# A change to a kernel

A Trainium2 kernel in raw Bass. Each change is traced through the code before it is run; then its result is given, and at the end why.

## The inputs

From the reference program:

~~~python
kernel_name = 'mk_seq_postln_d1_jaxref_r4_95c1f3'
~~~

The reference program's inputs, by name, type and shape:

~~~text
L0_attn_x: float32 [8, 1024, 256]
L0_attn_w_q: float32 [256, 256]
L0_attn_s_q: float32 []
L0_attn_b_q: float32 [256]
L0_attn_w_k: float32 [256, 256]
L0_attn_s_k: float32 []
L0_attn_b_k: float32 [256]
L0_attn_w_v: float32 [256, 256]
L0_attn_s_v: float32 []
L0_attn_b_v: float32 [256]
L0_attn_w_o: float32 [256, 256]
L0_attn_s_o: float32 []
L0_attn_b_o: float32 [256]
L0_ffn_w_gate: float32 [704, 256]
L0_ffn_w_up: float32 [704, 256]
L0_ffn_w_down: float32 [256, 704]
~~~

## The kernel

This version passes the check below. Parts that the changes do not touch are left out, as marked.

~~~python
import itertools
import math
from contextlib import ExitStack
from dataclasses import dataclass
from typing import Callable
import concourse.bass as bass
from concourse import mybir
F32 = mybir.dt.float32
F32R = mybir.dt.float32r
BF16 = mybir.dt.bfloat16
ALU = mybir.AluOpType
ACT = mybir.ActivationFunctionType
AX = mybir.AxisListType
P = 128
BANK = 512
NB, S, H = 8, 1024, 256
T = NB * S
NH, D = 16, 16
I = 704
BLK = 16
HC = H // P
GH = 4
NG = NH // GH
AV = 32
GP = GH // 2
HALF = P // 2
# ... lines 27 to 31 left out
KR = SLOTS * D
KM = KR + 2
SCORE_ORDER = (1, 3, 0, 2)
ALONE_ORDER = (1, 0, 3, 2)
RING = 3
PR = 3
PAIRS = 3
LOADS = 16 * 4 * SLOTS
NGR = NB * NG
READY = NGR - NG - 1
QH = S // BANK
SB = 16
MU = GH * (S // P)
AHEAD = 6
LEAD = 2 * AHEAD
BQ = 32
# ... lines 48 to 65 left out
class At:
    def __init__(self, r, k, unroll):
        self.r, self.k, self.u = r, k, unroll
    def plus(self, d):
        return At(self.r, self.k + d, self.u)
    def lin(self, a, c=0):
        return a * self.k + c if self.r is None else self.r * (a * self.u) + (a * self.k + c)
    def slot(self, n):
        return self.k % n
    def turn(self, n, a, c=0):
        if self.r is None:
            return a * (self.k // n) + c
        return self.r * (a * (self.u // n)) + (a * (self.k // n) + c)
    def ok(self, n):
        return self.r is not None or 0 <= self.k < n
# ... lines 81 to 89 left out
def wait(eng, sem, n):
    if isinstance(n, int):
        if n > 0:
            eng.wait_ge(sem, n)
    else:
        assert n.min_val > 0
        eng.wait_ge(sem, n)
class Chain:
    def __init__(self, eng, sem, per_step, i):
        self.eng, self.sem, self.n, self.per, self.i = eng, sem, 0, per_step, i
# ... lines 100 to 105 left out
def max_tile_at(u):
    return u % 2, (u // 2) % GP, u // GH
def max_column(u):
    half, pair, t = max_tile_at(u)
    return (half * GP + pair) * (S // P) + t
class MaximaOut:
    def __init__(self, turned_rows, mrow, turned, parted, arrived):
        self.turned_rows, self.mrow, self.turned, self.parted, self.arrived = turned_rows, mrow, turned, parted, arrived
    def turn(self, nc, dve, negmax, i):
        wait(dve, self.parted, i.lin(2))
        nc.vector.transpose(self.turned_rows[:, :], negmax[:, i.slot(RING)]).then_inc(self.turned, 1)
    def part(self, nc, pool, i):
        pool.wait_ge(self.turned, i.lin(1, 1))
        wait(pool, self.arrived, i.lin(ARRIVED))
# ... lines 120 to 123 left out
    def into_stack(self, sp, qs, i):
        sp.wait_ge(self.parted, i.lin(2, 2))
        for part in range(2):
            rows = qs[KR + part:P:HALF, i.slot(RING)].bitcast(F32).rearrange("a j (t b q) -> a (j t) b q", b=P // BQ,
                                                                             q=BQ)
            for b in range(P // BQ):
                sp.dma_start(rows[:, :, b, :], self.mrow[b * BQ:(b + 1) * BQ, part].bitcast(F32)
                             ).then_inc(self.arrived, 16)
def build(nc, x, w_q, s_q, b_q, w_k, s_k, b_k, w_v, s_v, b_v, w_o, s_o, b_o, w_gate, w_up, w_down, out):
    x_tok = x.rearrange("b s h -> (b s) h")
    out_tok = out.rearrange("b s h -> (b s) h")
    qk_dram = nc.dram_tensor("qk_parts", [2, 2, NB, H, S], F32, kind="Internal").ap()
# ... lines 136 to 138 left out
    with ExitStack() as ctx:
        sb = lambda name, shape, dt=F32: ctx.enter_context(nc.sbuf_tensor(name, shape, dt))
        sem = lambda name: ctx.enter_context(nc.semaphore(name))
        local = lambda inner: lambda name, shape, dt=F32: inner.enter_context(nc.sbuf_tensor(name, shape, dt))
        ps = ctx.enter_context(nc.psum_tensor("ps", [P, 8, BANK], F32))
        ident = sb("ident", [P, P])
        wT = sb("wT", [P, 2, HC, H])
        s_all = sb("s_all", [P, 4])
        b_col = sb("b_col", [P, 2, HC])
        b_row = sb("b_row", [P, 2, H])
        amax_w = sb("amax_w", [P, 3, 8 * H // BLK])
        rcp_w = sb("rcp_w", [P, 3, 8 * H // BLK])
        numbers = sb("numbers", [P, 4])
        qs = sb("qs", [P, RING, GP, S], F32R)
# ... lines 153 to 158 stand in the diff
        sums = sb("sums", [GH * SB, QH, BANK // SB])
        maxima_out = MaximaOut(turned_rows, mrow, sem("mrow_turned"), sem("mrow_parted"), sem("mrow_in"))
        qk_stored = [sem(f"qk_stored{j}") for j in range(2)]
        craw_ready = sem("craw_ready")
        craw_stored = [sem(f"craw_stored{j}") for j in range(QH)]
        rden_ready = sem("rden_ready")
        rden_stored = sem("rden_stored")
# ... lines 166 to 168 left out
        qk_consts_in = [sem(f"qk_consts_in{j}") for j in range(2)]
        vo_consts_in = sem("vo_consts_in")
        ffn_w_in = [sem(f"ffn_w_in{j}") for j in range(3)]
        qk_float = sem("qk_float")
        v_ready = sem("v_ready")
        wt_psum = sem("wt_psum")
        wt_ready = sem("wt_ready")
        wt_split = sem("wt_split")
        scales_done = sem("scales_done")
        with ExitStack() as inner:
            sbi = local(inner)
# ... lines 180 to 186 stand in the diff
        wguT = sb("wguT", [P, 2, HC, 2 * I], F32R)
        wdT = sb("wdT", [P, (I + P - 1) // P, H])
        buffers = feed_buffers(sb)
        room = sb("room", [P, PR * GH * BANK])
        fq = sb("fq", [P, 3 * 4 * H])
        wd = sb("wd", [P, HC, I])
        spare = sb("spare", [P, 1])
        third = feed(nc, sem, room, fq, buffers, x_tok, ctx_dram, rden_dram, out_tok, ps, ident, wT, s_all, b_row,
                     wguT, wd, wdT, wt_psum, wt_ready, wt_split, numbers, sums, craw_ready, craw_stored, rden_ready, rden_stored,
                     ready_dram, pairs, pair_in, passing_stored)
# ... lines 197 to 203 stand in the diff
            @block.sync
            def _(sp):
                first.sync(sp)
                second.sync(sp)
                third.sync(sp, range(TILES_RUN))
            @block.gpsimd
            def _(pool):
                first.gpsimd(pool)
                second.gpsimd(pool)
                third.gpsimd(pool, range(TILES_RUN))
            @block.tensor
            def _(pe):
                first.tensor(pe)
                second.tensor(pe)
                third.tensor(pe, range(FILL, TILES_RUN))
            @block.scalar
            def _(act):
                first.scalar(act)
                second.scalar(act)
                third.scalar(act, range(FILL, TILES_RUN))
            @block.vector
            def _(dve):
                first.vector(dve)
# ... lines 227 to 233 stand in the diff
    MAX_FROM = S // C + 3
    MAX_PER = 4
    TURN = MAX_FROM + MU // MAX_PER
    LAST = NTILES - S // P
    MX, QK, VV = 2, 4, 6
    w_nat = (vals[:, LAST:].rearrange("p t h d -> p (t h d)")[:, 0:4 * HC * H]
             .rearrange("p (m c h) -> p m c h", m=4, c=HC))
    xh = qs[:, 2].rearrange("p j n -> p (j n)").rearrange("p (s c n) -> p s c n", s=2, c=HC)
    wqk = sb("wqk", [P, 2, 2, HC, H], F32R)
    xin = sb("xin", [P, 2, TJ, H])
    xT = sb("xT", [P, 2, HC, C])
    xl = sb("xl", [P, 2, HC, C], F32R)
    qf = sb("qf", [P, 2, C])
# ... lines 247 to 253 stand in the diff
    v_ones = sem("v_ones")
    wT_psum = sem("wT_psum")
    wT_ready = sem("wT_ready")
    w_split = sem("w_split")
    x_in = [sem(f"x_in{j}") for j in range(2)]
    xT_psum = sem("xT_psum")
    xT_ready = sem("xT_ready")
# ... lines 261 to 263 left out
    qk_split = sem("qk_split")
    ones_ready = sem("ones_ready")
    v_psum = sem("v_psum")
    max_psum = sem("max_psum0")
    max_read = sem("max_read0")
    max_whole = sem("max_whole0")
    def w_bank(m):
        return (MX, MX + 1, VV, MX)[m]
    def units(i):
        first = (i.k - MAX_FROM) * MAX_PER
        if i.k < MAX_FROM:
            return [None] * MAX_PER
        return [u if u < MU + LEAD else None for u in range(first, first + MAX_PER)]
    def unit_at(u):
        group, n = divmod(u, MU)
# ... lines 279 to 285 left out
    def chunks():
        return (At(None, k, 2) for k in range(NCH))
# ... lines 288 to 290 left out
    def sync(sp):
# ... lines 292 to 294 left out
        load_chunk(sp, At(None, 0, 2))
        load_weights(1)
        load_weights(2)
        load_chunk(sp, At(None, 1, 2))
        load_weights(3)
        def first_groups(i):
            for group, first in ((0, S // C), (1, TURN - 4)):
                if i.k == first:
                    for n in range(S // C):
                        sp.wait_ge(qk_stored[n], 64)
# ... lines 305 to 308 left out
        def stage_weights(job):
            if job is None:
                return
            wait(sp, scales_done, 3 * job)
# ... lines 313 to 316 left out
        for i in chunks():
# ... lines 318 to 321 left out
            for m in range(4):
                sp.wait_ge(qk_split, i.lin(4, m + 1))
                half = qk_dram[m // 2].rearrange("t b (c p) n -> b c p t n", p=P)
                half = half[bass.ds(i.turn(2, 1), 1), m % 2, :, :, i.slot(2) * C:(i.slot(2) + 1) * C]
                sp.dma_start(half.rearrange("b p t n -> (b p) t n"),
                             parts[:, i.slot(2), m].bitcast(F32)).then_inc(qk_stored[i.slot(2)], 16)
    def gpsimd(pool):
# ... lines 329 to 332 left out
        for m in range(2):
            pool.dma_start(s_all[:, m:m + 1], ss[m].partition_broadcast(P)).then_inc(qk_consts_in[m], 16)
            pool.dma_start(b_col[:, m], bs[m].rearrange("(c p) -> p c", p=P),
                           allow_slow_non_contiguous=True).then_inc(qk_consts_in[m], 16)
        for m in range(2, 4):
            pool.dma_start(s_all[:, m:m + 1], ss[m].partition_broadcast(P)).then_inc(vo_consts_in, 16)
            pool.dma_start(b_row[:, m - 2], bs[m].partition_broadcast(P)).then_inc(vo_consts_in, 16)
# ... lines 340 to 345 left out
        for half in range(2):
            top = half * HALF
            nc.gpsimd.memset(ks[top + P // 4:top + HALF, :, :, :].bitcast(F32), 1.0).then_inc(ones_ready, 1)
# ... lines 349 to 352 left out
    def tensor(pe):
        def weights_by_input(m):
# ... lines 355 to 357 left out
            for c in range(HC):
                for o in range(HC):
                    last = nc.tensor.transpose(ps[:, w_bank(m), c * H + o * P:c * H + (o + 1) * P],
                                               w_nat[:, m, o, c * P:(c + 1) * P], ident[:, :])
            last.then_inc(wT_psum, 1)
        def transpose_x(i):
            pe.wait_ge(x_in[i.slot(2)], i.turn(2, 16, 16))
            wait(pe, xT_ready, i.lin(1))
            for c in range(HC):
                for j in range(TJ):
                    last = nc.tensor.transpose(ps[:, c, j * P:(j + 1) * P],
                                               xin[:, i.slot(2), j, c * P:(c + 1) * P], ident[:, :])
            last.then_inc(xT_psum, 1)
        def max_unit(i, k):
# ... lines 372 to 374 left out
            group, t, pair, bank = unit_at(u)
            if u % MU == 0:
                pe.wait_ge(stack_in[group], LOADS)
            wait(pe, max_read, u)
            for half in range(2):
                rows = slice(half * HALF, half * HALF + KR)
                last = nc.tensor.matmul(ps[:, MX + half, :], qs[rows, group, pair, t * P:(t + 1) * P],
                                        ks[rows, group, pair, bank * BANK:(bank + 1) * BANK],
                                        start=True, stop=True)
            last.then_inc(max_psum, 1)
        def queries_and_keys(i, m):
            wait(pe, qk_float, i.lin(4, m - 1))
            for n, (a, b) in enumerate(PROJECTED):
# ... lines 388 to 390 left out
                for c in range(HC):
                    last = nc.tensor.matmul(ps[:, QK + m % 2, :], wqk[:, a, m // 2, c, (m % 2) * P:(m % 2 + 1) * P],
                                            x_half[:, i.slot(2), c, :], start=n == 0 and c == 0,
                                            stop=n == len(PROJECTED) - 1 and c == HC - 1)
            last.then_inc(qk_psum, 1)
        def values(i, j):
            if j % 2 == 0:
                wait(pe, v_ready, i.lin(2, j // 2 - 1))
            for c in range(HC):
                last = nc.tensor.matmul(ps[:, VV + j // 2, (j % 2) * H:(j % 2 + 1) * H],
                                        xT[:, i.slot(2), c, j * P:(j + 1) * P], wT[:, 0, c, :],
                                        start=c == 0, stop=c == HC - 1)
            if j % 2 == 1:
                last.then_inc(v_psum, 1)
# ... lines 405 to 439 left out
        pe.wait_ge(max_read, MU + LEAD)
        pe.wait_ge(v_ones, 2)
    def scalar(act):
        def copy_xT(i):
# ... lines 444 to 446 left out
            wait(act, v_psum, i.lin(2, -2))
# ... lines 448 to 454 left out
        def copy_qk(i, m):
            act.wait_ge(qk_psum, i.lin(4, m + 1))
            wait(act, qk_split, i.lin(4, m - 1))
# ... lines 458 to 460 left out
            nc.scalar.activation(parts[:, i.slot(2), m, 0], ps[:, QK + m % 2, :], ACT.Identity,
                                 bias=b_col[:, m // 2, m % 2:m % 2 + 1],
                                 scale=s_all[:, m // 2:m // 2 + 1]).then_inc(qk_float, 1)
# ... lines 464 to 467 left out
        for i in chunks():
# ... lines 469 to 472 left out
            wait(act, qk_stored[i.slot(2)], i.turn(2, 64))
            if i.k == 0:
                act.wait_ge(qk_consts_in[0], 32)
            copy_qk(i, 0)
            copy_qk(i, 1)
            if i.k == 0:
                copy_xT(i.plus(1))
                act.wait_ge(qk_consts_in[1], 32)
            copy_qk(i, 2)
            copy_qk(i, 3)
    def vector(dve):
        def take_max(i, k):
            u = units(i)[k]
            if u is not None:
                group, t, pair, bank = unit_at(u)
                dve.wait_ge(max_psum, u + 1)
                both = halfmax[:, group, bank].rearrange("p (a n) -> p a n", a=2)
                nc.vector.tensor_reduce(both[:, :, pair * (S // P) + t:pair * (S // P) + t + 1], ps[:, MX:MX + 2, :],
                                        AX.X, ALU.max, negate=True).then_inc(max_read, 1)
        def whole_max(group, tiles, done):
            whole, first, second = (a.rearrange("p (h t) -> p h t", t=S // P)[:, :, 0:tiles]
                                    for a in (negmax[:, group], halfmax[:, group, 0], halfmax[:, group, 1]))
            dve.wait_ge(max_read, done)
            nc.vector.tensor_tensor(whole, first, second, ALU.min).then_inc(max_whole, 1)
# ... lines 497 to 504 left out
        def split_qk(i, m):
            p = parts[:, i.slot(2), m]
            dve.wait_ge(qk_float, i.lin(4, m + 1))
            nc.vector.tensor_tensor(p[:, 1], qf[:, m % 2], p[:, 0].bitcast(F32),
                                    ALU.subtract).then_inc(qk_split, 1)
        def weight_scales(job):
# ... lines 511 to 515 left out
            nc.vector.tensor_reduce(amax_w[0:np_, job, 0:nb], w, AX.X, ALU.max,
                                    apply_absolute_value=True).then_inc(scales_done, 1)
            dve.wait_ge(scales_done, 3 * job + 1)
            nc.vector.tensor_scalar(amax_w[0:np_, job, 0:nb], amax_w[0:np_, job, 0:nb], 1.0 / 6.0, 1e-12,
                                    ALU.mult, ALU.max).then_inc(scales_done, 1)
            dve.wait_ge(scales_done, 3 * job + 2)
            nc.vector.reciprocal(rcp_w[0:np_, job, 0:nb], amax_w[0:np_, job, 0:nb]).then_inc(scales_done, 1)
        def values(i, n):
            dve.wait_ge(v_psum, i.lin(2, n + 1))
            for j in (2 * n, 2 * n + 1):
                last = nc.vector.scalar_tensor_tensor(
                    out=vals[:, i.k * TJ + j, :, 0:D],
                    in0=ps[:, VV + n, (j % 2) * H:(j % 2 + 1) * H].rearrange("p (h d) -> p h d", d=D),
                    scalar=s_all[:, 2:3], in1=b_row[:, 0].rearrange("p (h d) -> p h d", d=D),
                    op0=ALU.mult, op1=ALU.add)
            last.then_inc(v_ready, 1)
# ... lines 532 to 534 left out
        for i in chunks():
            if i.k == TURN:
                dve.wait_ge(max_whole, 1)
# ... lines 538 to 544 left out
            if i.k == 0:
                split_x(i.plus(1))
                dve.wait_ge(vo_consts_in, 64)
                dve.wait_ge(wT_psum, 3)
            if i.k == NTILES // TJ - S // C:
                dve.wait_ge(wT_psum, 4)
            values(i, 0)
# ... lines 552 to 554 left out
            if i.k == TURN - 1:
                whole_max(0, S // P, MU)
            split_qk(i, 3)
            values(i, 1)
            weight_scales(scale_job(i.plus(-1)))
        whole_max(1, LEAD // GH, MU + LEAD)
# ... lines 561 to 566 left out
def invert_sums(nc, dve, i, sums, craw_stored, rden_ready):
    for qh in range(QH):
        dve.wait_ge(craw_stored[qh], i.lin(32, 32))
    nc.vector.reciprocal(sums[:, :, :], sums[:, :, :]).then_inc(rden_ready, 1)
def store_rden(sp, i, rden_dram, sums, rden_ready, rden_stored):
    sp.wait_ge(rden_ready, i.lin(1, 1))
    n = i.lin(1)
    for qh in range(QH):
        dst = rden_dram[bass.ds((n % NG) * GH, GH), bass.ds((n // NG) * S + qh * BANK, BANK)]
        sp.dma_start(dst.rearrange("h (s n) -> h s n", s=SB), sums[:, qh]).then_inc(rden_stored, 16)
# ... lines 577 to 590 left out
def load_stack(eng, i, side, j, qk_dram, stack, stack_in):
    n = i.slot(RING)
    groups = qk_dram[side].rearrange("t b (g j a d) n -> t (b g) a d j n", d=D, a=2, j=GP)
    part = (PARTS_Q, PARTS_K)[side][j]
    for half in range(2):
        src = groups[part, bass.ds(i.lin(1), 1), half].rearrange("x d j n -> (x d) j n")
        at = half * HALF + j * D
        eng.dma_start(stack[at:at + D, n].bitcast(F32), src).then_inc(stack_in[n], 16)
def load_stacks(eng, i, qk_dram, qs, ks, stack_in):
    for side, stack in enumerate((qs, ks)):
# ... lines 601 to 607 stand in the diff
    ST = QH * KT
    SRING = 3
    MX, SC, PV = 0, 4, 7
    WB = I // 8
    FQ_PER_GROUP = 8
    FQ_STEPS = 6 * (2 * len(MIDS) + 5)
    prob = room[:, :].rearrange("p (r h n) -> p r h n", r=PR, h=GH)
# ... lines 615 to 620 stand in the diff
    fq_chain = sem("fq_chain")
    passing_in = sem("passing_in")
    passing_ready = sem("passing_ready")
    def projections_done(eng):
        for j in range(2):
            eng.wait_ge(qk_stored[j], 64 * (T // BANK // 2))
        eng.wait_ge(v_ready, 2 * (T // BANK))
    BARE = (NGR - 1) * ST - AHEAD
    BARE_BANKS = (0, 2, 3, 4)
    WT = 5
    PIECES = 2
    FILL_PE = {(NGR - 1) * ST + 2: (1, 0), (NGR - 1) * ST + 3: (1, 1),
               (NGR - 1) * ST + 6: (2, 0), (NGR - 1) * ST + 7: (2, 1)}
    FILL_ACT = {(NGR - 1) * ST + 6: (1, 1), (NGR - 1) * ST + 8: (2, 2), (NGR - 1) * ST + 11: (2, 1)}
    TURNS = NGR * ST // KT - 4
# ... lines 636 to 642 stand in the diff
        for tile in range(NGR * ST * GH):
            if len(pv) <= TURNS and tile == turn_tile(len(pv) - 1):
                ring[tile % SRING], taken = pv[-1], ring[tile % SRING]
                pv.append(taken)
# ... lines 647 to 656 stand in the diff
        return ALONE_ORDER if paired(i, s) else SCORE_ORDER
    def score_bank(i, s, n):
        if paired(i, s):
            return BARE_BANKS[((number(i, s) - BARE - 1) * GH + n) % len(BARE_BANKS)]
        return score_banks[number(i, s) * GH + n]
    def prob_slot(i, s):
        return (i.k * ST + s) % PR
    def scores_due(i, s, n):
        return s * GH + n - (len(BARE_BANKS) if paired(i, s) else SRING) + 1
    def items():
        for g in range(1, NGR):
# ... lines 668 to 673 stand in the diff
        if s < ST - AHEAD:
            return i.plus(1), 2 * (s + AHEAD)
        return i.plus(2), 2 * (s - (ST - AHEAD))
    def sync(sp):
        projections_done(sp)
        def store(i, qh):
            sp.wait_ge(craw_ready, i.lin(QH, qh + 1))
            n = i.lin(1)
            sp.dma_start(ctx_dram[bass.ds(n % NG, 1), :, bass.ds((n // NG) * S + qh * BANK, BANK)]
                         .rearrange("a p n -> (a p) n"), craw[:, qh]).then_inc(craw_stored[qh], 16)
            if qh == 0:
                wait(sp, rden_stored, i.lin(16 * QH))
            sp.dma_start(sums[:, qh], craw[D:P:AV, qh, :].rearrange("h (s n) -> h s n", s=SB)
                         ).then_inc(craw_stored[qh], 16)
        def load_passing(p):
            done = (p // (NG) + 1) * NG
            for qh in range(QH):
                sp.wait_ge(craw_stored[qh], 32 * done)
            sp.wait_ge(rden_stored, 16 * QH * done)
            wait(sp, passing_stored, 16 * p)
# ... lines 694 to 698 left out
        for i in groups():
            if i.ok(NGR - 2):
                wait(sp, pv_done, i.lin(ST))
                load_stacks(sp, i.plus(2), qk_dram, qs, ks, stack_in)
            if i.k == 0:
                for j in range(2):
                    sp.dma_start(wgu[:, j], ffn_ws[j].rearrange("(j p) h -> p j h", p=WB)).then_inc(ffn_w_in[j], 16)
                sp.dma_start(wd[:, :, :], ffn_ws[2].rearrange("(c p) i -> p c i", p=P)).then_inc(ffn_w_in[2], 16)
            if i.plus(-1).ok(NGR):
                store_rden(sp, i.plus(-1), rden_dram, sums, rden_ready, rden_stored)
            if i.plus(-NG - 1).ok(READY):
                store_passing(i.k - NG - 1)
            if i.ok(NGR):
                store(i, 0)
            if i.plus(-NG).ok(READY):
                load_passing(i.k - NG)
            if i.ok(NGR - 1):
                maxima_out.into_stack(sp, qs, i.plus(1))
            if i.k == NGR - 3:
                sp.wait_ge(passing_stored, 16 * PAIRS)
                for p in range(PAIRS):
                    load_ready(sp, p, ready_dram, pairs, pair_in)
# ... lines 721 to 737 stand in the diff
                pe.wait_ge(maxima_out.arrived, i.lin(ARRIVED, ARRIVED))
            wait(pe, prob_ready, i.lin(ST * GH, scores_due(i, s, n)))
            ended = number(i, s) // KT - 1
# ... lines 741 to 747 stand in the diff
            qh, kt = divmod(s, KT)
            pair, half = divmod(score_order(i, s)[n], 2)
            rows = slice(half * HALF, half * HALF + KM)
            nc.tensor.matmul(ps[:, score_bank(i, s, n), :],
# ... lines 752 to 771 stand in the diff
                        pe.wait_ge(prob_ready, turn_tile(row(i, s) - 1) - SRING + 1)
                    else:
                        wait(pe, craw_ready, i.lin(QH, qh))
                if i.k == 0 and s == 0:
                    pe.wait_ge(v_ready, 2 * (T // BANK))
# ... lines 777 to 785 stand in the diff
            if not 0 <= u < 2 * HC:
                return
            m, c = divmod(u, HC)
            if n == 0:
                pe.wait_ge(fq_chain, FQ_STEPS)
            if piece == 0:
                wait(pe, wt_split, u)
            for j in range(4 * piece, 4 * piece + 4):
                last = nc.tensor.transpose(ps[:, WT + j // 4, (j % 4) * WB:(j % 4 + 1) * WB],
# ... lines 795 to 829 stand in the diff
            for n in tiles:
                act.wait_ge(score_psum, i.lin(ST * GH, s * GH + n + 1))
                nc.scalar.activation(prob[:, prob_slot(i, s), score_order(i, s)[n], :],
                                     ps[:, score_bank(i, s, n), :],
                                     ACT.Exp, scale=float(D) ** -0.5).then_inc(prob_ready, 1)
        def copy_values(i, qh):
            act.wait_ge(pv_done, i.lin(ST, (qh + 1) * KT))
            wait(act, craw_stored[qh], i.lin(32))
            nc.scalar.activation(craw[:, qh], ps[:, value_banks[i.k * QH + qh], :], ACT.Copy).then_inc(craw_ready, 1)
        for i in groups():
            for s in range(ST):
# ... lines 841 to 848 stand in the diff
                    copy_values(before, qh)
                if j.ok(NGR):
                    exps(j, t, range(first, GH))
                if number(i, s) == NGR * ST - 1:
                    nc.scalar.activation(spare[:, :], numbers[:, 0:1], ACT.Silu)
                if number(i, s) in FILL_ACT:
                    k, lag = FILL_ACT[number(i, s)]
# ... lines 856 to 861 stand in the diff
            across = ps[:, WT:WT + 2, 0:4 * WB]
            high, low = (wguT[:, part, c, m * I:(m + 1) * I].rearrange("p (b n) -> p b n", b=2)
                         for part in range(2))
            nc.vector.tensor_copy(high, across).then_inc(wt_ready, 1)
            dve.wait_ge(wt_ready, u + 1)
            nc.vector.tensor_tensor(low, across, high.bitcast(F32), ALU.subtract).then_inc(wt_split, 1)
        for i in groups():
            if i.k < 0:
                continue
            for s in range(ST):
                if i.k == NGR - 1 and s == 4:
                    for u in range(2 * HC):
                        weights_across(u)
# ... lines 875 to 890 stand in the diff
        group = [1]
        def link(ins):
            n[0] += 1
            ins.then_inc(fq_chain, 1)
            pool.wait_ge(fq_chain, n[0])
            if n[0] % FQ_PER_GROUP == 0:
                next_maxima()
        def pass_pair(p):
# ... lines 899 to 901 left out
            for j in range(2):
                last = nc.gpsimd.tensor_tensor(passing[:, 1, j], passing[:, 1, j], b_row[:, 1], ALU.add)
            last.then_inc(passing_ready, 1)
        def next_maxima():
            maxima_out.part(nc, pool, At(None, group[0], RING))
# ... lines 907 to 911 left out
        pool.wait_ge(scales_done, 9)
        for job in range(3):
            pool.wait_ge(ffn_w_in[job], 16)
        for job, half in itertools.product(range(3), range(2)):
            w, np_, nb = ffn_weight_jobs(wgu, wd)[job]
            nb = nb // 2
            blocks = slice(half * nb, (half + 1) * nb)
            w = w[:, blocks]
            norm, mag, tmp = (f[0:np_, 0:nb * BLK].rearrange("p (n e) -> p n e", e=BLK) for f in fq)
            rcp = rcp_w[0:np_, job, blocks].unsqueeze(2).to_broadcast([np_, nb, BLK])
            scale = amax_w[0:np_, job, blocks].unsqueeze(2).to_broadcast([np_, nb, BLK])
# ... lines 923 to 934 left out
        while group[0] < NGR:
            next_maxima()
    return Programs(sync, gpsimd, tensor, scalar, vector)
def feed_buffers(sb):
    IC = (I + P - 1) // P
    NBX, NBH = H // BLK, I // BLK
# ... lines 941 to 948 left out
    blocks = sb("blocks", [P, 2, 3, NBH + NBX])
# ... lines 950 to 955 left out
def feed(nc, sem, room, first_room, buffers, x_tok, ctx_dram, rden_dram, out_tok, ps, ident, wT, s_all, b_row, wguT, wd, wdT,
# ... lines 957 to 959 left out
    IC = (I + P - 1) // P
    DN, WO, HT, GU = (0, 7), 1, 2, 4
    U = 7
    NBX, NBH = H // BLK, I // BLK
# ... lines 964 to 974 left out
    (stats, mv, rstd, centre, bend_of_x, bend_of_h, xm, xqT, blocks, hm, hg, hq, hT, fin) = buffers
# ... lines 976 to 993 left out
    second = lambda t: 1 + t.slot(2)
    x_across = ps[:, HT + 1, H:2 * H]
    def due(eng, name, n):
        wait(eng, sems[name], min(n, NT) if isinstance(n, int) else n)
    def each(ks):
        return (At(None, k, U) for k in ks)
    def sync(sp, ks):
        def load(t):
# ... lines 1002 to 1009 left out
            else:
                if p == READY:
                    for qh in range(QH):
                        sp.wait_ge(craw_stored[qh], 32 * NGR)
                    sp.wait_ge(rden_stored, 16 * QH * NGR)
# ... lines 1015 to 1037 left out
    def tensor(pe, ks, cs=range(HC)):
        def output_projection(t):
            pair, half = t.k // 2, t.k % 2
            if 0 in cs:
                if t.k < RAW:
                    pe.wait_ge(pair_in[pair % PAIRS], pair_loads(pair))
# ... lines 1044 to 1046 left out
            for c in cs:
                last = nc.tensor.matmul(ps[:, WO, 0:H], pairs[:, pair % PAIRS, 0, c, half * P:(half + 1) * P], wT[:, 1, c, :],
                                        start=c == 0, stop=c == HC - 1)
            if HC - 1 in cs:
                last.then_inc(sems["wo_psum"], 1)
        def gate_and_up(t):
            due(pe, "xqT_ready", t.lin(1, 1))
            due(pe, "h_made", t.lin(1))
            for n0 in range(0, 2 * I, BANK):
                n1 = min(n0 + BANK, 2 * I)
                for n, (a, b) in enumerate(PRODUCTS):
                    for c in range(HC):
                        last = nc.tensor.matmul(ps[:, GU + n0 // BANK, 0:n1 - n0], xqT[:, a, c, :],
                                                wguT[:, b, c, n0:n1], start=n == 0 and c == 0,
                                                stop=n == len(PRODUCTS) - 1 and c == HC - 1)
                if n0 < I <= n1:
                    last.then_inc(sems["gate_psum"], 1)
            last.then_inc(sems["up_psum"], 1)
        def h_by_width(t):
            due(pe, "hq_ready", t.lin(1, 1))
            for c in (4, 5, 0, 1, 2, 3):
                rows, columns = across(t, c)
                last = nc.tensor.transpose(ps[rows, HT + c // 4, (c % 4) * P:(c % 4 + 1) * P],
                                           hq[:, columns], ident[:, :])
                if c in (3, IC - 1):
                    last.then_inc(sems["hT_psum"], 1)
        def wd_across(n):
            pe.wait_ge(wt_ready, 2 * HC + n)
            for c in (2 * n, 2 * n + 1):
                for tile in range(1 if c < IC - 1 else 2):
                    rows, columns = across(At(None, tile, U), c)
                    if tile == 1:
                        pe.wait_ge(craw_ready, QH * NGR)
                    for o in range(HC):
                        last = nc.tensor.transpose(
                            ps[rows, DN[tile], (c % 2) * H + o * P:(c % 2) * H + (o + 1) * P],
                            wd[:, o, columns], ident[:, :])
            last.then_inc(wt_psum, 1)
        def down(t):
            due(pe, "z_used", t.lin(1, -1))
            if t.k == 0:
                pe.wait_ge(wt_ready, 2 * HC + IC // 2)
            for c in (4, 0, 1, 2, 3):
                if c in (4, 0):
                    pe.wait_ge(sems["hT_ready"], t.lin(2, 1 if c == 4 else 2))
                last = nc.tensor.matmul(ps[:, DN[t.slot(2)], 0:H], hT[:, c, :], wdT[:, c, :],
                                        start=c == 4, stop=False)
            last.then_inc(sems["dn_read"], 1)
            if t.slot(2) == 0 and t.k < NT - 2:
                return
            for tile in (t.plus(-1), t) if t.k < NT - 2 else (t,):
                rows = part_of(tile, IC - 1)
                nc.tensor.matmul(ps[:, DN[tile.slot(2)], 0:H], hT[rows, IC - 1, :], wdT[rows, IC - 1, :],
                                 start=False, stop=True).then_inc(sems["dn_psum"], 1)
        def x1_by_width(t):
# ... lines 1102 to 1104 left out
            for c in range(HC):
                last = nc.tensor.transpose(x_across[:, c * P:(c + 1) * P], xq[:, c * P:(c + 1) * P],
# ... lines 1107 to 1116 left out
    def scalar(act, ks, lags=range(10)):
# ... lines 1118 to 1141 left out
        def copy_hT(t):
# ... lines 1143 to 1146 left out
            rows = part_of(t, IC - 1)
# ... lines 1148 to 1170 left out
        def copy_wd(n):
            act.wait_ge(wt_psum, 2 * HC + n + 1)
            whole = min(2, IC - 1 - 2 * n)
            last = nc.scalar.activation(wdT[:, 2 * n:2 * n + whole, :],
                                        ps[:, DN[0], 0:whole * H].rearrange("p (c o) -> p c o", o=H), ACT.Copy)
            for tile in range(0 if whole == 2 else 2):
                rows = part_of(At(None, tile, U), IC - 1)
                last = nc.scalar.activation(wdT[rows, IC - 1, :], ps[rows, DN[tile], H:2 * H], ACT.Copy)
# ... lines 1179 to 1191 left out
    def vector(dve, ks):
# ... lines 1193 to 1220 left out
        for i in each(ks):
# ... lines 1222 to 1236 left out
            if on1:
                due(dve, "wo_psum", t1.lin(1, 1))
                pair, half = t1.k // 2, t1.k % 2
# ... lines 1240 to 1304 left out
    def gpsimd(pool, ks):
# ... lines 1306 to 1311 left out
        for i in each(ks):
            if RAW <= i.k < NT:
                pair, half = i.k // 2, i.k % 2
# ... lines 1315 to 1368 left out
~~~

## The check

Each version is built for the chip and then run in the instruction-level simulator with its race detector on. The run must end, and the outputs must be finite and agree with the reference within bounds. A version can fail by a data race, a semaphore race, a deadlock, NaN or inf, wrong values, a read of memory that it has not written, or a refusal by the build. The simulator fills memory that was never written with NaN and refuses most reads of bytes that still belong to an earlier tile.

## Change 1, to the kernel above

~~~diff
--- before.py
+++ after.py
@@ -153,6 +153,7 @@
         ks = sb("ks", [P, RING, GP, S], F32R)
         stack_in = [sem(f"stack_in{j}") for j in range(RING)]
         negmax = sb("negmax", [P, RING, MU])
+        halfmax = sb("halfmax", [P, 2, QH, MU])
         turned_rows = sb("turned_rows", [P, MU])
         mrow = sb("mrow", [P, 2, MU], F32R)
         craw = sb("craw", [P, QH, BANK])
@@ -180,7 +181,7 @@
             vals = sbi("vals", [P, NTILES, NH, DV])
             first = project(nc, sbi, sem, x_tok, (w_q, w_k, w_v, w_o), (s_q, s_k, s_v, s_o), (b_q, b_k, b_v, b_o),
                             (w_gate, w_up, w_down), amax_w, rcp_w, scales_done, qk_dram, vals, ps, ident, wT, s_all, b_col, b_row, numbers, weights_in, qk_consts_in,
-                            vo_consts_in, qs, ks, stack_in, negmax, maxima_out, qk_stored, qk_float,
+                            vo_consts_in, qs, ks, stack_in, negmax, halfmax, maxima_out, qk_stored, qk_float,
                             v_ready)
         passing = sb("passing", [P, 3, HC, 2 * P])
         pairs = sb("pairs", [P, PAIRS, 3, HC, 2 * P])
@@ -197,7 +198,7 @@
         with ExitStack() as inner:
             second = attend(nc, local(inner), sem, room, qk_dram, vals, ctx_dram, rden_dram, ps, ident,
                             (w_gate, w_up, w_down), amax_w, rcp_w, scales_done, ffn_w_in, wguT, wdT, qs, ks, stack_in,
-                            negmax, maxima_out, qk_stored, qk_float, v_ready, wt_ready, wt_split, craw, sums,
+                            negmax, halfmax, maxima_out, qk_stored, qk_float, v_ready, wt_ready, wt_split, craw, sums,
                             craw_ready, craw_stored, rden_ready, rden_stored, x_tok, ready_dram, passing, pairs, pair_in, passing_stored, b_row,
                             [fq[:, j * 4 * H:(j + 1) * 4 * H] for j in range(3)], wd, wt_psum, numbers, spare, third)
         with nc.Block() as block:
@@ -227,7 +228,7 @@
                 second.vector(dve)
                 third.vector(dve, range(FILL, TILES_RUN))
 def project(nc, sb, sem, x_tok, ws, ss, bs, ffn_ws, amax_w, rcp_w, scales_done, qk_dram, vals, ps, ident, wT, s_all, b_col, b_row, numbers, weights_in,
-            qk_consts_in, vo_consts_in, qs, ks, stack_in, negmax, maxima_out, qk_stored, qk_float, v_ready):
+            qk_consts_in, vo_consts_in, qs, ks, stack_in, negmax, halfmax, maxima_out, qk_stored, qk_float, v_ready):
     C = BANK
     NCH = T // C
     TJ = C // P
@@ -247,7 +248,6 @@
     parts = sb("parts", [P, 2, 4, 2, C], F32R)
     stage = sb("stage", [P, 8 * H])
     stage_in = sem("stage_in")
-    halfmax = sb("halfmax", [P, 2, 2, MU])
     ident_zero = sem("ident_zero")
     ident_ready = sem("ident_ready")
     numbers_ready = sem("numbers_ready")
@@ -601,7 +601,7 @@
         for j in range(len(PARTS_Q)):
             load_stack(eng, i, side, j, qk_dram, stack, stack_in)
 def attend(nc, sb, sem, room, qk_dram, vals, ctx_dram, rden_dram, ps, ident, ffn_ws, amax_w, rcp_w,
-           scales_done, ffn_w_in, wguT, wdT, qs, ks, stack_in, negmax, maxima_out, qk_stored, qk_float, v_ready, wt_ready, wt_split, craw, sums,
+           scales_done, ffn_w_in, wguT, wdT, qs, ks, stack_in, negmax, halfmax, maxima_out, qk_stored, qk_float, v_ready, wt_ready, wt_split, craw, sums,
            craw_ready, craw_stored, rden_ready, rden_stored, x_tok, ready_dram, passing, pairs, pair_in, passing_stored, b_row, fq, wd,
            wt_psum, numbers, spare, fill):
     KT = S // P
@@ -615,6 +615,7 @@
     wgu = sb("wgu", [WB, 2, 8, H])
     max_psum = sem("max_psum")
     max_read = sem("max_read")
+    max_whole = sem("max_whole")
     score_psum = sem("score_psum")
     prob_ready = sem("prob_ready")
     pv_done = sem("pv_done")
@@ -636,7 +637,7 @@
     def number(i, s):
         return i.k * ST + s
     def turn_tile(row):
-        return ((row + 1) * KT + 2) * GH + 2
+        return ((row + 1) * KT + 2) * GH
     def bank_table():
         ring, pv = [SC + n for n in range(SRING)], [PV]
         table = []
@@ -647,10 +648,20 @@
             table.append(ring[tile % SRING])
         return table, pv + [pv[-1]] * (NGR * ST // KT - len(pv))
     score_banks, value_banks = bank_table()
+    LAG = 6
+    QUARTER = BANK // GH
+    def blocks():
+        tile, quarter, last = 0, 0, GH * (BARE + 1)
+        while tile < last:
+            tiles = range(tile, min(tile + (2 if tile % (KT * GH) == LAG else 3), last))
+            tile = tiles.stop
+            end = GH * (BARE - 1) if tile == last else max(0, min(tile - LAG, GH * (BARE - 1)))
+            yield tiles, range(quarter, end)
+            quarter = end
+    def step_at(step):
+        return At(None, step // ST, RING), step % ST
     def row(i, s):
         return number(i, s) // KT
-    def turns(i, s):
-        return row(i, s) < TURNS
     def paired(i, s):
         return number(i, s) > BARE
     def score_order(i, s):
@@ -668,6 +679,8 @@
             for u in range(LEAD if g == 1 else 0, MU):
                 yield g, u
     item = {which: n for n, which in enumerate(items())}
+    def max_number(i, u, bank):
+        return QH * item[i.k, u] + bank
     def groups():
         return (At(None, k, RING) for k in range(-1, NGR))
     def maxima(i, s):
@@ -721,17 +734,16 @@
             if i.ok(NGR):
                 store(i, 1)
     def tensor(pe):
-        def max_due(i, u):
-            if u == 0:
+        def max_bank(i, u, bank):
+            if u == 0 and bank == 0:
                 pe.wait_ge(stack_in[i.slot(RING)], i.turn(RING, LOADS, LOADS))
-            wait(pe, max_read, item[i.k, u] - 1)
-        def max_bank(i, u, bank):
+            wait(pe, max_read, max_number(i, u, bank) - 3)
             half, pair, t = max_tile_at(u)
             rows = slice(half * HALF, half * HALF + KR)
-            return nc.tensor.matmul(ps[:, MX + 2 * (item[i.k, u] % 2) + bank, :],
-                                    qs[rows, i.slot(RING), pair, t * P:(t + 1) * P],
-                                    ks[rows, i.slot(RING), pair, bank * BANK:(bank + 1) * BANK],
-                                    start=True, stop=True)
+            nc.tensor.matmul(ps[:, MX + max_number(i, u, bank) % 4, :],
+                             qs[rows, i.slot(RING), pair, t * P:(t + 1) * P],
+                             ks[rows, i.slot(RING), pair, bank * BANK:(bank + 1) * BANK],
+                             start=True, stop=True).then_inc(max_psum, 1)
         def score_tile(i, s, n):
             slot = i.slot(RING)
             if s == 0 and n == 0:
@@ -741,7 +753,7 @@
             if 0 <= ended < TURNS and number(i, s) * GH + n == turn_tile(ended):
                 pe.wait_ge(craw_ready, ended + 1)
             if number(i, s) == BARE + 1 and n == 0:
-                pe.wait_ge(max_read, len(item))
+                pe.wait_ge(max_read, QH * len(item))
             if i.k == 0 and s * GH + n < SRING:
                 pe.wait_ge(qk_float, 4 * (T // BANK) - 1 + n % 2)
                 pe.wait_ge(v_ready, 2 * (T // BANK) - 1)
@@ -752,20 +764,18 @@
                              ks[rows, slot, pair, kt * P:(kt + 1) * P],
                              qs[rows, slot, pair, qh * BANK:(qh + 1) * BANK],
                              start=True, stop=True).then_inc(score_psum, 1)
-        def max_and_scores(j, u, ahead, first):
-            if j is not None:
-                max_due(j, u)
-            for bank in range(QH):
-                if j is not None:
-                    last = max_bank(j, u, bank)
-                    if bank == QH - 1:
-                        last.then_inc(max_psum, 1)
-                if ahead is not None:
-                    score_tile(*ahead, first + bank)
-        def values(i, s, half):
+        def max_and_score(tile):
+            step, n = divmod(tile, GH)
+            if step > 0:
+                j, u = maxima(*step_at(step - 1))
+                if j.ok(NGR):
+                    max_bank(j, u + n // QH, n % QH)
+            score_tile(*step_at(step), n)
+        def values(step, quarters):
+            i, s = step_at(step)
             qh, kt = divmod(s, KT)
-            cols = slice(half * BANK // 2, (half + 1) * BANK // 2)
-            if half == 0:
+            cols = slice(quarters.start * QUARTER, quarters.stop * QUARTER)
+            if quarters.start == 0:
                 pe.wait_ge(prob_ready, i.lin(ST * GH, (s + 1) * GH))
                 if kt == 0 and row(i, s) > 0:
                     if row(i, s) <= TURNS:
@@ -777,9 +787,9 @@
             for h in range(GH):
                 last = nc.tensor.matmul(ps[h * AV:h * AV + DV, value_banks[row(i, s)], cols],
                                         vals[:, i.k // NG * KT + kt, i.k % NG * GH + h, :],
-                                        prob[:, prob_slot(i, s), h, cols], start=kt == 0 and half == 0,
-                                        stop=kt == KT - 1 and half == 1)
-            if half == 1:
+                                        prob[:, prob_slot(i, s), h, cols], start=kt == 0 and quarters.start == 0,
+                                        stop=kt == KT - 1 and quarters.stop == GH)
+            if quarters.stop == GH:
                 last.then_inc(pv_done, 1)
         def weights_across(n):
             u, piece = divmod(n, PIECES)
@@ -795,35 +805,26 @@
                                            wgu[:, m, j, c * P:(c + 1) * P], ident[0:WB, 0:WB])
             if piece == PIECES - 1:
                 last.then_inc(wt_psum, 1)
-        piece = [0]
-        for i in groups():
-            for s in range(ST - 1 if i.k < 0 else 0, ST):
-                ahead = (i.plus(1), 0) if s == ST - 1 else (i, s + 1)
-                ahead = ahead if ahead[0].ok(NGR) else None
-                j, u = maxima(i, s)
-                j = j if j.ok(NGR) and i.k >= 0 else None
-                max_and_scores(j, u, ahead, 0)
-                before = (i, s - 1) if s else (i.plus(-1), ST - 1)
-                if number(i, s) >= BARE:
-                    max_and_scores(None, None, ahead, 2)
-                    for half in range(2):
-                        values(*before, half)
-                    if number(i, s) in FILL_PE:
-                        k, c = FILL_PE[number(i, s)]
-                        fill.tensor(pe, [k], [c])
-                    else:
-                        weights_across(piece[0])
-                        piece[0] += 1
-                    continue
-                ends = s % KT == 0 and before[0].ok(NGR) and not turns(*before)
-                if before[0].ok(NGR):
-                    for half in range(2 if ends else 1):
-                        values(*before, half)
-                max_and_scores(j, u + 1, ahead, 2)
-                if before[0].ok(NGR) and not ends:
-                    values(*before, 1)
+        for tiles, quarters in blocks():
+            for tile in tiles:
+                max_and_score(tile)
+            for step in range(quarters.start // GH, -(-quarters.stop // GH)):
+                values(step, range(max(quarters.start - GH * step, 0), min(quarters.stop - GH * step, GH)))
+        piece = 0
+        for step in range(BARE, NGR * ST):
+            if step + 1 < NGR * ST:
+                for n in range(GH):
+                    score_tile(*step_at(step + 1), n)
+            for half in range(2):
+                values(step - 1, range(2 * half, 2 * half + 2))
+            if step in FILL_PE:
+                k, c = FILL_PE[step]
+                fill.tensor(pe, [k], [c])
+            else:
+                weights_across(piece)
+                piece += 1
         for half in range(2):
-            values(At(None, NGR - 1, RING), ST - 1, half)
+            values(NGR * ST - 1, range(2 * half, 2 * half + 2))
     def scalar(act):
         def exps(i, s, tiles):
             wait(act, pv_done, i.lin(ST, s - (PR - 1)))
@@ -841,8 +842,6 @@
                 j, t = (i.plus(1), 0) if s == ST - 1 else (i, s + 1)
                 before, qh = (i, s // KT - 1) if s else (i.plus(-1), QH - 1)
                 first = GH - 1 if number(i, s) >= BARE else GH // 2
-                if before.ok(NGR) and before.k * QH + qh < TURNS:
-                    first = GH
                 if j.ok(NGR):
                     exps(j, t, range(0, first))
                 if s % KT == 0 and before.ok(NGR):
@@ -856,6 +855,12 @@
                     fill.scalar(act, [k], [lag])
         copy_values(At(None, NGR - 1, RING), QH - 1)
     def vector(dve):
+        def whole_max(i):
+            known = LEAD // GH if i.k == 1 else 0
+            whole, first, second = (a.rearrange("p (h t) -> p h t", t=S // P)[:, :, known:]
+                                    for a in (negmax[:, i.slot(RING)], halfmax[:, i.slot(2), 0], halfmax[:, i.slot(2), 1]))
+            dve.wait_ge(max_read, max_number(i, MU - 1, QH - 1) + 1)
+            nc.vector.tensor_tensor(whole, first, second, ALU.min).then_inc(max_whole, 1)
         def weights_across(u):
             m, c = divmod(u, HC)
             dve.wait_ge(wt_psum, u + 1)
@@ -875,16 +880,19 @@
                 if s == 4 and i.plus(-1).ok(NGR):
                     invert_sums(nc, dve, i.plus(-1), sums, craw_stored, rden_ready)
                 j, first = maxima(i, s)
-                for u in (first, first + 1):
+                for u, bank in itertools.product((first, first + 1), range(QH)):
                     if j.ok(NGR):
-                        bank = MX + 2 * (item[j.k, u] % 2)
-                        dve.wait_ge(max_psum, j.lin(MU, u + 1 - MU - LEAD))
-                        nc.vector.tensor_reduce(negmax[:, j.slot(RING), max_column(u):max_column(u) + 1],
-                                                ps[:, bank:bank + 2, :], AX.XY, ALU.max,
+                        column = max_column(u)
+                        dve.wait_ge(max_psum, max_number(j, u, bank) + 1)
+                        nc.vector.tensor_reduce(halfmax[:, j.slot(2), bank, column:column + 1],
+                                                ps[:, MX + max_number(j, u, bank) % 4, :], AX.X, ALU.max,
                                                 negate=True).then_inc(max_read, 1)
                     if s == ST - AHEAD and u == 0 and i.ok(NGR - 1):
-                        dve.wait_ge(max_read, item[i.k + 1, MU - 1] + 1)
-                        maxima_out.turn(nc, dve, negmax, i.plus(1))
+                        if bank == 0:
+                            whole_max(i.plus(1))
+                        else:
+                            dve.wait_ge(max_whole, i.lin(1, 1))
+                            maxima_out.turn(nc, dve, negmax, i.plus(1))
         fill.vector(dve, range(FILL))
     def gpsimd(pool):
         n = [0]
~~~

### Trace

1. Hunks in order.
 - `halfmax [P,2,QH,MU]` (512 B per partition) moves from `project`'s local stack to the outer one, and is passed to `project` and `attend`.
 - A new semaphore `max_whole` is added in `attend`; `project` has its own, built as `max_whole0`.
 - `turn_tile` loses its `+ 2`, which touches PSUM banks 4-7.
 - `blocks`, `step_at`, `LAG = 6` and `QUARTER = 128` are added; `turns` goes.
 - `max_number` is added. `max_psum` and `max_read` now count single banks, and maxima cycle through banks 0-3.
 - `values` takes ranges of quarters, and the PE loop is rewritten.
 - ACT loses `first = GH`.
 - DVE reduces each bank into `halfmax`, then `whole_max` writes `negmax`, then the turn follows.

2. Space and layout. `halfmax` existed during `project`, so that peak is unchanged. `vals` and `passing`, `pairs`, `wguT` all follow the outer buffers, so they shift together by 512 B and their deliberate overlap keeps its offsets. In `project` `halfmax` came after `wqk` to `stage`, so their offsets from `vals` hold too. The attend phase grows by 512 B. `feed_buffers` is left out, so that total cannot be formed.

3. Constants: NGR=32, ST=16, KT=8, MU=32, LEAD=12, BARE=31*16-6=490. Do the blocks cover every tile and quarter? From tile 0 the stops are 3, 6, 8 (6%32==6 gives two tiles), 11, 14, ..., 32, 35, 38, 40. The period is 32. Quarters run to stop-6: stop 8 gives 0-1, stop 38 ends at 32, stop 40 gives 32-33. Last trips: stop 1958 gives 1952, 1960 gives 1954, 1963 gives min(1957,1956)=1956, and 1964 leaves the empty range 1956..1956. Steps 0-488 have values and steps 0-490 have scores. The second loop scores 491-511 and does values 489-510, and the tail does 511. Nothing is missed or doubled.

4. Maxima order. For tile 4(m+1)+n, `maxima(*step_at(step - 1))` gives items 2m and 2m+1, with bank n%2, so `max_number` is 4m+n, i.e. tile-4. First: step 1 gives group 1, u=12, number 0. Last: step 490, m=489, gives group 31, u=30 and 31, numbers up to 1959. `len(item)` is 20+30*32=980, so `QH * len(item)` is 1960, which is reached at tile 1963 before the wait at tile 1964. Writer N waits `max_read` >= N-3, so the read of N-4 from the same bank is complete. DVE waits `max_number + 1` in the same ascending order. The ring is exact.

5. Does the bank table still end where the tail needs it? Turn tiles are 40+32r; mod 3 the slots go 1, 0, 2. From ring [4,5,6], pv 7: r0 [4,7,6]/5; r1 [5,7,6]/4; r2 [5,7,4]/6; r3 [5,6,4]/7; r4 [7,6,4]/5; r5 [7,6,5]/4; r6 [7,4,5]/6; r7 [6,4,5]/7; r8 [6,4,7]/5; r9 [6,5,7]/4; r10 [4,5,7]/6; r11 [4,5,6]/7. The period is 12, and `TURNS` = 60 is five periods. Rows 60-63 therefore use bank 7 and the ring is 4, 5, 6, as the tail's banks 5, 6 (`WT`) and 0, 2, 3, 4 (`BARE_BANKS`) require.

6. Is a turned bank taken too early? Row 1 writes bank 5 from quarter 32, issued after tile 39. Slot 1's previous tile is 37. `pe.wait_ge(prob_ready, turn_tile(row(i, s) - 1) - SRING + 1)` is 40-3+1=38, so tile 37 has been read by its exp. Tiles 38 and 39 use slots 2 and 0. Tile 40 takes bank 7 after `craw_ready` >= 1, and `ended` = 10//8-1 = 0 matches. No PSUM collision remains there.

7. Does removing `first = GH` make a cycle? ACT now does exps 36 and 37, `copy_values` of row 0 (needs `pv_done` 8), then 38 and 39. PE issues tiles 35-37 (tile 37 needs `prob_ready` 35), then quarters 29-31, giving `pv_done` 8. Exps 36-37 need `pv_done` 7, which quarters below 28 satisfy at stop 35. Quarter 32 needs `prob_ready` 38, which is met before the copy. Tile 40 needs the copy, which needs only issued work. In general tile T needs exp T-3, whose own `pv_done` wait needs quarters below T-11 at most, or below T-9 where a row's copy stands ahead of that exp on ACT, while quarters below T-8 have been issued. Row 61 starts with quarter 1952 and waits `craw_ready` 61; row 60 closed its values at stop 1958 and ACT copies it after tile 1957. No cycle.

8. Accumulation by quarters. `start=kt == 0 and quarters.start == 0` fires once per row and head. The Trainium skill's PSUM page states that it clears the bits of the whole bank on the quadrants written; each head has its own 32 partitions. Later columns at kt 0 find clear bits and overwrite, and later kt add. A call never starts mid-step without an earlier call having done the step's `prob_ready` wait. The `prob` slot is reused only after `pv_done` s-2, which needs the last quarter.

9. Who writes `halfmax` before `whole_max`? Groups from 2 on write all 32 columns of slot k%2 in both banks. Group 1 has columns t 0-2 reduced in `project`, whose `whole_max(1, LEAD // GH, ...)` writes `negmax` t 0-2; `known` = 3 makes the new op read and write only t 3-7, which u 12-31 fill. Project's column a*16+pair*8+t equals `max_column`. No unwritten byte is read. Taking `ALU.min` of two negated maxima is the negated whole maximum.

10. DVE ordering. The Vector page of the Trainium skill warns that a same-engine read after write needs a semaphore. `whole_max` waits `max_read` up to `max_number(i, MU - 1, QH - 1) + 1`; the turn waits `max_whole` >= k+1, and `whole_max` has run for groups 1..k+1, exactly k+1 times. The next write into the same `halfmax` slot is group k+3, after that wait. At k=30 `j` is group 32 and is skipped, yet both bank trips still run `whole_max` and the turn. Overwriting `negmax` slot (k+1)%3 follows the turn of group k-2, whose completion the later `parted` wait implies. `project`'s last `whole_max` is closed by the same `max_read` wait, since the reduces that raise it come later on VectorE; the old turn read the same `negmax` columns.

11. Longer cycles. The turn of group k+1 follows the reduce of group k+2 u=0 bank 0 at tile 64k+44, whose stacks SP loads after `pv_done` 16k, reached at stop 64k+6. SP's earlier entries need copies of row 2k-1, available just after. `invert_sums` at step 16k+4 needs that copy as well, and PE reaches it at tile 64k+6 without waiting for DVE's later reads. `arrived` is needed only at tile 64k+64. The stack reload also follows all scores of group k-1.

12. Tail. At step 490 score tile 1967 waits `prob_ready` 1964, so banks 4-6 have been read before the transposes into 5 and 6. `FILL_PE` keys and the piece counter give the same order as before.

13. Weighing. No race, cycle, stale read or wrong flag appeared. The riskiest new access is row 1's first values into the bank of tile 37, closed by the `turn_tile(...) - SRING + 1` wait; next is `whole_max`, closed by its `max_read` and `max_whole` waits. What remains is 512 B in an attend total not fully shown. The forecast is that it passes.

Verdict before the run: it passes the check (chance of passing: 88 in 100).

### Result

The version passed the check. It also gave the right result on a Trainium2 chip.

## Why change 1 passed

A near version failed with a data race:

~~~text
RaceCondition: Single-core race (core 0)
WRITE(halves) without proper synchronization with prior op READ(parts) that updates qk_stored1 to 496, but this WRITE only waited on qk_stored1 >= 448. The prior op is SDMA packets on HWDGE queue of SP (qSPDynamicHW) engines 0,1,2,3,4,5,6,7,8,9,10,11,12,13,14,15 (#103 on engine 0).
Prior Instruction I-227 :  SP DMACopy wait:S[qk_split]>=63 out=[dt.float32@qk_parts_set+6029824:[[1024, 128], [2097152, 2], [1, 512]]] in=[dt.float32@parts_set+6144:[[8192, 128], [512, 2], [1, 512]]] queue=qSPDynamicHW mode=Copy oob_is_err=True cce_op=AluOpType.bypass single_packet=False ant_dge_precooked=True  update:S[qk_stored1]+=16
[cut]
~~~

From that version to this one (the hunks that bear on the fault; 5 others are left out):

~~~diff
--- before.py
+++ after.py
@@ -154,4 +154,5 @@
         stack_in = [sem(f"stack_in{j}") for j in range(RING)]
         negmax = sb("negmax", [P, RING, MU])
+        halfmax = sb("halfmax", [P, 2, QH, MU])
         turned_rows = sb("turned_rows", [P, MU])
         mrow = sb("mrow", [P, 2, MU], F32R)
@@ -602,5 +602,5 @@
             load_stack(eng, i, side, j, qk_dram, stack, stack_in)
 def attend(nc, sb, sem, room, qk_dram, vals, ctx_dram, rden_dram, ps, ident, ffn_ws, amax_w, rcp_w,
-           scales_done, ffn_w_in, wguT, wdT, qs, ks, stack_in, negmax, maxima_out, qk_stored, qk_float, v_ready, wt_ready, wt_split, craw, sums,
+           scales_done, ffn_w_in, wguT, wdT, qs, ks, stack_in, negmax, halfmax, maxima_out, qk_stored, qk_float, v_ready, wt_ready, wt_split, craw, sums,
            craw_ready, craw_stored, rden_ready, rden_stored, x_tok, ready_dram, passing, pairs, pair_in, passing_stored, b_row, fq, wd,
            wt_psum, numbers, spare, fill):
@@ -860,5 +859,5 @@
             known = LEAD // GH if i.k == 1 else 0
             whole, first, second = (a.rearrange("p (h t) -> p h t", t=S // P)[:, :, known:]
-                                    for a in (negmax[:, i.slot(RING)], halves[:, i.slot(2), 0], halves[:, i.slot(2), 1]))
+                                    for a in (negmax[:, i.slot(RING)], halfmax[:, i.slot(2), 0], halfmax[:, i.slot(2), 1]))
             dve.wait_ge(max_read, max_number(i, MU - 1, QH - 1) + 1)
             nc.vector.tensor_tensor(whole, first, second, ALU.min).then_inc(max_whole, 1)
@@ -886,5 +885,5 @@
                         column = max_column(u)
                         dve.wait_ge(max_psum, max_number(j, u, bank) + 1)
-                        nc.vector.tensor_reduce(halves[:, j.slot(2), bank, column:column + 1],
+                        nc.vector.tensor_reduce(halfmax[:, j.slot(2), bank, column:column + 1],
                                                 ps[:, MX + max_number(j, u, bank) % 4, :], AX.X, ALU.max,
                                                 negate=True).then_inc(max_read, 1)
~~~

The per-bank reduce results need a home whose bytes nothing else still uses when VectorE begins the attend phase. This version moves one allocation to the outer stack, `halfmax = sb("halfmax", [P, 2, QH, MU])`, and both `project` and `attend` write that same buffer. Its bytes are never lent to another tensor.

The near version kept a separate tensor `halves`. Its allocation is not printed, but `halves` is not among `attend`'s parameters, so it is one of `attend`'s local tensors, which reuse the space of `project`'s closed stack. The message names the pair: a WRITE to `halves` against SP's DMA I-227 reading `parts`. That DMA brings `qk_stored1` to 496, while the write had waited only for 448. VectorE's first reduces wait on `max_psum`, and that chain does not require the last stores of `parts`. 496 is 31 increments of 16, within the total of 512 that `projections_done` asks for; which engines call that helper stands partly in left-out lines.

With the buffer outside, the first attend writes meet only earlier uses of `halfmax` itself. Group 1's `whole_max` starts at `known` = 3, and `project` has already put columns t 0-2 into `negmax`. Groups alternate on `j.slot(2)`, with `max_whole` between `whole_max` and the turn.

The trace in hindsight. The forecast was right. Step 2 comes nearest to what decided it: it notes that `halfmax` moves to the outer stack and that later tensors overlap `project`'s space. It treats the move only as a matter of space and offsets, and never says that an attend-local buffer would land on `parts` while SP's stores still read it. Step 13 ranks the turned bank and `whole_max` as the riskiest accesses; the near version shows placement was one too. The recounted numbers hold: 980 items, 1960 banks, the twelve-row bank period, blocks ending at tile 1964. Steps 2 and 10 rest in part on left-out lines. The result settles the unformed space total, as far as the check can see.

To carry over. When a later phase gains a scratch buffer, check whether its allocation reuses bytes of a closed earlier stack, and whether the first writer's waits cover the last DMA that reads those bytes.
